# A change to a kernel

A Trainium2 kernel in raw Bass. Each change is traced through the code before it is run; then its result is given, and at the end why.

## The inputs

From the reference program:

~~~python
kernel_name = 'mk_conv_preact_d4_conv_nchw64_r2_ab813c'
~~~

The reference program's inputs, by name, type and shape:

~~~text
x: float32 [16, 32, 32, 32]
L0_conv_codebooks: float32 [8, 512, 32]
L1_conv_w_hidden: float32 [192, 32]
L1_conv_b_hidden: float32 [192]
L1_conv_w_dw: float32 [192, 3, 3]
L1_conv_b_dw: float32 [192]
L1_conv_w_proj: float32 [32, 64]
L1_conv_b_proj: float32 [32]
L1_conv_ln_w: float32 [64]
L1_conv_ln_b: float32 [64]
L2_conv_w_ud: float32 [32, 32, 9]
L2_conv_b_ud: float32 [32]
L2_conv_w_du: float32 [32, 32, 9]
L2_conv_b_du: float32 [32]
L2_conv_w_lr: float32 [32, 32, 9]
L2_conv_b_lr: float32 [32]
L2_conv_w_rl: float32 [32, 32, 9]
L2_conv_b_rl: float32 [32]
L3_conv_w_off: float32 [18, 32, 3, 3]
L3_conv_b_off: float32 [18]
L3_conv_g_gn_off: float32 [18]
L3_conv_b_gn_off: float32 [18]
L3_conv_w_dsc: float32 [32, 32, 9, 1]
L3_conv_b_dsc: float32 [32]
L3_conv_g_gn: float32 [32]
L3_conv_b_gn: float32 [32]
~~~

## The kernel

This version passes the check below. Parts that the changes do not touch are left out, as marked.

~~~python
from contextlib import ExitStack
import concourse.bass as bass
from concourse import mybir
F32 = mybir.dt.float32
BF16 = mybir.dt.bfloat16
F16 = mybir.dt.float16
U32 = mybir.dt.uint32
ALU = mybir.AluOpType
ACT = mybir.ActivationFunctionType
AX_X = mybir.AxisListType.X
P = 128
B, C, H, W = 16, 32, 32, 32
G = P // C
J = B // G
HW = H * W
BANK = 512
EPS = 1e-5
START = 1
NC, K = 8, 512
HALF = HW // 2
# ... lines 21 to 44 left out
def block_l0(nc, ps, X, io, const):
    ident16, iota, eps = const["ident16"], const["iota"], const["eps"]
    minus_iota, one, block_ones = const["minus_iota"], const["one"], const["block_ones"]
    with ExitStack() as ctx:
        def t(name, shape, dt=F32):
            return ctx.enter_context(nc.sbuf_tensor("l0_" + name, shape, dt))
        semaphores = []
        def sem(name):
            semaphores.append(ctx.enter_context(nc.semaphore("l0_" + name)))
            return semaphores[-1]
        res = t("res", [P, UNITS, HALF])
        stats = t("stats", [P, J, 2, 6])
        mv = t("mv", [P, J, 2])
        std = t("std", [P, J])
        rstd = t("rstd", [P, J])
# ... lines 60 to 88 left out
        s_in = sem("in")
# ... lines 90 to 115 left out
        s_off = sem("off_middle")
        s_product = sem("product")
        s_side = sem("side")
        s_sign = sem("sign")
        s_signed = sem("signed")
        s_out = sem("out")
        s_alone = sem("alone")
# ... lines 123 to 485 left out
PATCH = 8
PAIRS = H // PATCH
TOKT = HW // P
HID = 6 * C
QC = 2 * C
PADW = W + 2
TAPROWS = 3 * C + 4
PIX = PATCH * PATCH
PRODS = 4 + 4 * (PIX - 4) // 2
def block_l1(nc, ps, X, io, const):
    ident, eps = const["ident"], const["eps"]
    with ExitStack() as ctx:
        def t(name, shape, dt=F32):
            return ctx.enter_context(nc.sbuf_tensor("l1_" + name, shape, dt))
        semaphores = []
        def sem(name):
            semaphores.append(ctx.enter_context(nc.semaphore("l1_" + name)))
            return semaphores[-1]
        stats = t("stats", [P, J, 2, 6])
        mv = t("mv", [P, J, 2])
        std = t("std", [P, J])
        rstd = t("rstd", [P, J])
# ... lines 508 to 524 left out
        mean = t("mean", [P, TOKT])
# ... lines 526 to 533 left out
        s_in = sem("in")
# ... lines 535 to 538 left out
        s_xn = sem("xn")
# ... lines 540 to 556 left out
        s_out = sem("out")
        s_alone = sem("alone")
# ... lines 559 to 647 left out
            def quarter(j, prev, last):
                for g in range(G):
                    ahead = (g + 1, j) if g + 1 < G else None if last else (0, j + 1)
                    behind = (g - 1, j) if g else None if prev is None else (G - 1, prev)
                    dft(g, j, prev is None)
                    if ahead is not None:
                        conv(*ahead, (0, 1))
                    inverse(g, j)
                    if behind is not None:
                        turn(*behind)
                    if ahead is not None:
                        conv(*ahead, (2, 3))
                    if behind is not None:
                        project(*behind)
# ... lines 662 to 695 left out
            def quarter(j, prev, last):
                for g in range(G):
                    ahead = (g + 1, j) if g + 1 < G else None if last else (0, j + 1)
                    behind = (g - 1, j) if g else None if prev is None else (G - 1, prev)
                    for h in range(2):
                        act.wait_ge(s_dft, START + j * (4 * G) + (4 * g + h + 1))
                        act.wait_ge(s_prod, START + j * (2 * G) + (max(0, 2 * g - 1 + h) if g else 0))
                        nc.scalar.copy(qf[:, h, :], ps[0:PRODS, 2 + 2 * h, :]).then_inc(s_qf, 1)
                    if ahead is not None:
                        copy_qkv(*ahead, (0, 1))
                    if behind is not None:
                        copy_yt(*behind)
                    if ahead is not None:
                        copy_qkv(*ahead, (2,))
                    act.wait_ge(s_ln, START + j * (G * LN_STEPS) + (g * LN_STEPS + 4))
                    nc.scalar.activation(pstd[:], vsum[:], ACT.Sqrt, bias=eps[:],
                                         scale=1.0 / QC).then_inc(s_pstd, 1)
                    if ahead is not None:
                        copy_qkv(*ahead, (3,))
                    if g == 0 and prev is not None:
                        add_bias(prev)
                    if not last:
                        if g == 0:
                            for i in range(G):
                                act.wait_ge(s_xi[i], START + j * (16 * 3) + 16 * 3)
                        for n in range(3 * g, min(3 * g + 3, ACT_TAPS)):
                            lay_tap(nc.scalar.copy, n, j + 1).then_inc(s_xta, 1)
# ... lines 723 to 747 left out
        def _(dve):
            for i, js in enumerate((range(1), range(1, J))):
                for j in js:
                    for h in range(2):
                        at = j * HW + h * HALF
# ... lines 753 to 773 left out
            def add_output(j):
                xj = X[:, bass.ds(j * HW, HW)].rearrange("p (a r b c) -> p b a r c", r=PATCH, b=PAIRS, c=PATCH)
                for u in range(2):
                    dve.wait_ge(s_biased, START + j * 2 + (u + 1))
                    src = biased[:, u, :].rearrange("p (a x r c) -> p x a r c", x=2, r=PATCH, c=PATCH)
                    for x in range(2):
                        nc.vector.tensor_tensor(xj[:, 2 * u + x], xj[:, 2 * u + x], src[:, x],
                                                ALU.add).then_inc(s_out, 1)
            def quarter(j, prev, last):
# ... lines 783 to 822 left out
BLK = W // G
ROW = BLK + 2
SHIFTS = (-1, 0, 1)
STEPS = H - 1
DIRS = 4
def block_l2(nc, ps, X, io, const):
    ident, eps = const["ident"], const["eps"]
    with ExitStack() as ctx:
        def t(name, shape, dt=F32):
            return ctx.enter_context(nc.sbuf_tensor("l2_" + name, shape, dt))
        semaphores = []
        def sem(name):
            semaphores.append(ctx.enter_context(nc.semaphore("l2_" + name)))
            return semaphores[-1]
        stats = t("stats", [P, J, 2, 6])
        mv = t("mv", [P, J, 2])
        std = t("std", [P, J])
        rstd = t("rstd", [P, J])
        xn = t("xn", [P, J, HW])
        rows = t("rows", [P, H, B, ROW])
        columns = t("columns", [P, W, B, ROW])
        wt = t("wt", [P, DIRS, len(SHIFTS), P])
        bias = t("bias", [P, DIRS])
        s_in = sem("in")
# ... lines 847 to 849 left out
        s_xn = sem("xn")
# ... lines 851 to 854 left out
        s_out = sem("out")
# ... lines 856 to 867 left out
        def bank(turn, n, half):
# ... lines 869 to 873 left out
            first = 4 * BLK // 2 * half + n
            return z.rearrange("p (x b y) -> p x b y", x=BLK // 2, b=B), \
                columns[:, first:first + 4 * (BLK // 2 - 1) + 1:4, :, 1:1 + BLK]
        def leave(copy, e, turn, half, wait):
            wait(s_turned, START + 2 * turn + half + 1)
            for n in ((0, 1) if e == "dve" else (2, 3)):
                src, dst = bank(turn, n, half)
                copy(dst, src).then_inc(s_left[e], 1)
# ... lines 882 to 884 left out
        def _(sp):
            sp.dma_start(wt[:], io["l2_w"]).then_inc(s_in, 16)
            sp.dma_start(bias[:], io["l2_b"]).then_inc(s_in, 16)
            sp.wait_ge(s_in, START + 32)
        @block.gpsimd
        def _(pool):
            nc.gpsimd.memset(rows[:], 0.0).then_inc(s_border, 1)
            nc.gpsimd.memset(columns[:], 0.0).then_inc(s_border, 1)
        @block.tensor
        def _(pe):
# ... lines 895 to 898 left out
            for half in range(2):
                pe.wait_ge(s_xn, START + 2 * half + 2)
                for q in range(G):
                    for g in range(G):
                        image = xn[part(g), 2 * half:2 * half + 2].rearrange("p j (y x q) -> p q j y x", q=G, x=BLK)
                        mm = move(2 * g + half, g, q, image[:, q])
                mm.then_inc(s_turned, 1)
            for e in s_left:
                pe.wait_ge(s_left[e], START + 4)
            pe.wait_ge(s_in, START + 32)
            def step(d, i, parity, n):
# ... lines 910 to 914 left out
                for k, shift in enumerate(SHIFTS):
                    mm = pe.matmul(z, wt[:, d, k, :], line(d, previous(d, i), shift), start=False,
                                   stop=(k == len(SHIFTS) - 1))
                mm.then_inc(s_z, 1)
# ... lines 919 to 921 left out
            for half in range(2):
                for r in range(G):
                    for q in range(G):
                        at = 1 + BLK // 2 * half
                        mm = move(2 * q + half, q, r, rows[part(q), r::4, :, at:at + BLK // 2].rearrange("p y b x -> p x b y"))
                mm.then_inc(s_turned, 1)
# ... lines 928 to 932 left out
            for half in range(2):
                for g in range(G):
                    for r in range(G):
                        b = J * g + 2 * half
                        mm = move(2 * r + half, r, g, columns[part(r), :, b:b + 2, 1:1 + BLK].rearrange("p x j y -> p j y x"))
                mm.then_inc(s_turned, 1)
        @block.scalar
        def _(act):
            act.wait_ge(s_gn, START + 3 * J)
            nc.scalar.activation(std[:], mv[:, :, 1], ACT.Sqrt, bias=eps[:]).then_inc(s_std, 1)
            act.wait_ge(s_border, START + 2)
            for turn in range(2):
                for half in range(2):
                    leave(nc.scalar.copy, "act", turn, half, act.wait_ge)
        @block.vector
        def _(dve):
            dve.sem_inc(s_line, 1)
            for j in range(J):
                for h in range(2):
                    at = j * HW + h * HALF
                    nc.vector.bn_stats(stats[:, j, h, :], X[:, at:at + HALF]).then_inc(s_gn, 1)
            dve.wait_ge(s_gn, START + 2 * J)
            for j in range(J):
                nc.vector.bn_aggr(mv[:, j, :], stats[:, j]).then_inc(s_gn, 1)
            dve.wait_ge(s_std, START + 1)
            nc.vector.reciprocal(rstd[:], std[:]).then_inc(s_gn, 1)
            dve.wait_ge(s_gn, START + 3 * J + 1)
            for j in range(J):
                nc.vector.tensor_scalar(xn[:, j, :], X[:, j * HW:(j + 1) * HW], mv[:, j, 0:1], rstd[:, j:j + 1],
                                        ALU.subtract, ALU.mult).then_inc(s_xn, 1)
# ... lines 963 to 965 left out
            def step(d, i, parity, n):
# ... lines 967 to 969 left out
                nc.vector.scalar_tensor_tensor(out=row, in0=z, scalar=bias[:, d:d + 1], in1=row,
                                               op0=ALU.add, op1=ALU.max).then_inc(s_line, 1)
# ... lines 972 to 978 left out
                dve.wait_ge(s_left[e], START + 8)
            for d in range(2, DIRS):
                scan(dve, d, step)
            for half in range(2):
                dve.wait_ge(s_turned, START + 4 + half + 1)
                for r in range(G):
                    xj = X[:, HW * 2 * half:HW * (2 * half + 2)].rearrange("p (j y r x) -> p r j y x", j=2, r=G, x=W)
                    src = ps[:, 2 * r + half, :].rearrange("p (j y x) -> p j y x", j=2, x=W)
                    nc.vector.tensor_tensor(xj[:, r], xj[:, r], src, ALU.add).then_inc(s_out, 1)
            dve.wait_ge(s_out, START + 2 * G)
SNAKE = 9
MID = SNAKE // 2
# ... lines 991 to 1023 stand in the diff
        semaphores = []
        def sem(name):
            semaphores.append(ctx.enter_context(nc.semaphore("l3_" + name)))
            return semaphores[-1]
        xstats = t("xstats", [P, J, 2, 6])
        xmv = t("xmv", [P, J, 2])
        std = t("std", [P, J])
# ... lines 1031 to 1059 stand in the diff
        s_gavg = [sem("gavg_off"), sem("gavg_out")]
        s_gstd = [sem("gstd_off"), sem("gstd_out")]
        s_off = sem("off")
        s_cum = sem("cum")
# ... lines 1064 to 1086 stand in the diff
                    sp.dma_start(out[J * g + j].rearrange("c h w -> c (h w)"),
                                 X[C * g:C * g + C, HW * j:HW * (j + 1)]).then_inc(s_store, 16)
# ... lines 1089 to 1238 stand in the diff
        def _(pool):
# ... lines 1240 to 1264 stand in the diff
                for j in js:
                    for h in range(2):
                        at = j * HW + h * HALF
                        nc.vector.bn_stats(xstats[:, j, h, :], X[:, at:at + HALF]).then_inc(s_gn[i], 1)
                dve.wait_ge(s_gn[i], START + 2 * len(js))
                for j in js:
                    nc.vector.bn_aggr(xmv[:, j, :], xstats[:, j]).then_inc(s_gn[i], 1)
                dve.wait_ge(s_std, START + i + 1)
                nc.vector.reciprocal(rstd[:, js.start:js.stop], std[:, js.start:js.stop]).then_inc(s_gn[i], 1)
# ... lines 1274 to 1360 stand in the diff
def dft_matrices(np):
    y, x = np.divmod(np.arange(PIX), PATCH)
    fa, fb, fc, seen = [], [], [], set()
    for v in range(PATCH):
        for u in range(PATCH):
            if (v, u) in seen:
                continue
            mirror = (-v % PATCH, -u % PATCH)
            seen |= {(v, u), mirror}
            angle = 2 * np.pi * ((v * y + u * x) % PATCH) / PATCH
            re, im = np.cos(angle), -np.sin(angle)
            if mirror == (v, u):
# ... lines 1373 to 1379 left out
def lay_out(inputs, np):
# ... lines 1381 to 1383 left out
    a["codes"] = np.ascontiguousarray(books.reshape(NC, 2 * CHUNKS, P, C).transpose(2, 0, 1, 3))
# ... lines 1385 to 1408 left out
    taps = np.array([[inside[ky:ky + H, kx:kx + W] for ky in range(3)] for kx in range(3)] + [np.ones((3, H, W))])
# ... lines 1410 to 1428 left out
    a["l2_b"] = np.stack([np.tile(np.asarray(inputs["L2_conv_b_" + n]), G) for n in names], axis=1)
    def blocks(w, taps):
        m = np.zeros((G, C, taps, G, C), f)
        for g in range(G):
            m[g, :, :, g, 0:w.shape[0]] = w.transpose(1, 2, 0)
        return m.reshape(P, taps, P)
    def column(v):
        m = np.zeros((G, C), f)
        m[:, 0:len(v)] = v
        return m.reshape(P)
    g_in = {n: np.asarray(inputs["L3_conv_" + n]) for n in
            ("w_off", "b_off", "g_gn_off", "b_gn_off", "w_dsc", "b_dsc", "g_gn", "b_gn")}
    a["l3_w_off"] = blocks(g_in["w_off"][:OFFC].reshape(OFFC, C, 9), 9)
    a["l3_w_dsc"] = blocks(g_in["w_dsc"].reshape(C, C, SNAKE), SNAKE)
    a["l3_cols"] = np.stack([column(g_in["b_off"][:OFFC]), column(g_in["g_gn_off"][:OFFC]),
                             column(g_in["b_gn_off"][:OFFC]), column(g_in["b_dsc"]), column(g_in["g_gn"]),
                             column(g_in["b_gn"])], axis=1)
    sums = np.zeros((G, C, len(POINTS), G, C), f)
    for c, k in enumerate(POINTS):
        for i in range(k, MID) if k < MID else range(MID + 1, k + 1):
            for g in range(G):
                sums[g, i, c, g, :] = 1
# ... lines 1451 to 1456 stand in the diff
    with ExitStack() as ctx:
        def t(name, shape, dt=F32):
            return ctx.enter_context(nc.sbuf_tensor(name, shape, dt))
        X = t("X", [P, J * HW])
        ps = ctx.enter_context(nc.psum_tensor("ps", [P, 8, BANK], F32))
        const = {name: t("c_" + name, list(io[name].shape), io[name].dtype) for name in CONSTS}
        block_l0(nc, ps, X, io, const)
        block_l1(nc, ps, X, io, const)
        block_l2(nc, ps, X, io, const)
        block_l3(nc, ps, X, io, const, out)
def kernel(**inputs):
    import numpy as np
# ... lines 1469 to 1472 left out
    io = {n: nc.dram_tensor("in_" + n, a.shape, mybir.dt.from_np(a.dtype), kind="ExternalInput").ap()
          for n, a in arrays.items()}
    out = nc.dram_tensor("out", (B, C, H, W), F32, kind="ExternalOutput").ap()
    build_program(nc, io, out)
    r = run_bass_kernel_spmd(nc, [{"in_" + n: a for n, a in arrays.items()}], core_ids=[0])
    return r.results[0]["out"]
~~~

## The check

Each version is built for the chip and then run in the instruction-level simulator with its race detector on. The run must end, and the outputs must be finite and agree with the reference within bounds. A version can fail by a data race, a semaphore race, a deadlock, NaN or inf, wrong values, a read of memory that it has not written, or a refusal by the build. The simulator fills memory that was never written with NaN and refuses most reads of bytes that still belong to an earlier tile.

## Change 1, to the kernel above

~~~diff
--- before.py
+++ after.py
@@ -991,33 +991,27 @@
 EPITCH = W + 2 * MID
 OFFC = SNAKE + 1
 POINTS = [k for d in range(1, MID + 1) for k in (MID - d, MID + d)]
-ITEMS = [(k, m) for k in POINTS for m in range(abs(k - MID))]
-RING = 6
-OWN_SLOTS = (2, 3, 4, 5, 6, 7, 8, 9)
-AVERAGES = (0, 1)
-ACT_SLOTS = (1, 5, 7)
-DVE_PARTS = (1, 3, 5)
-CONV_SLOTS = {0: (0, 0, 5), 1: (0, 5, 9), 2: (1, 0, 5), 3: (1, 5, 9)}
-AVERAGES_OFF = (4, 5)
-ACT_OFF = (5, 9, 14, 16)
-DVE_OFF = (9, 11, 14)
-ADD_SLOT = 7
-def l3_schedule():
-    operands, used = [], {}
-    n = 0
-    while n < len(ITEMS):
-        k, m = ITEMS[n]
-        both = n + 1 < len(ITEMS) and ITEMS[n + 1][0] == k
-        operands.append((k, n, n + 1 if both else None))
-        used[n] = len(operands)
-        if both:
-            used[n + 1] = len(operands)
-        n += 2 if both else 1
-    return operands, used
+ITEMS = [(3, 0), (5, 0), (2, 0), (6, 0), (2, 1), (1, 0), (6, 1), (7, 0), (1, 1), (1, 2), (0, 0), (7, 1), (7, 2), (8, 0),
+         (0, 1), (0, 2), (0, 3), (8, 1), (8, 2), (8, 3)]
+NI, NP = len(ITEMS), len(POINTS)
+NT = 2 * NI
+PASSES = 2 * J
+ROWS = H // 2
+TERMS, SUMS, RAMPS, CUMS = 6, 6, 3, 2
+SIDE, CUM, RAMP, ACC = 0, 1, 3, 6
+PARTIALS = 2 * C
+FIRST_OF = [next(n for n, it in enumerate(ITEMS) if it[0] == k) for k in POINTS]
+LAST_OF = [max(n for n, it in enumerate(ITEMS) if it[0] == k) for k in POINTS]
+RAMP_OF = {}
+for _n, (_k, _m) in enumerate(ITEMS):
+    for _e in range(2):
+        if _m:
+            RAMP_OF[2 * _n + _e] = len(RAMP_OF)
+NR = len(RAMP_OF)
+TERM_OF = {q: t for t, q in RAMP_OF.items()}
+OWN = ((0, 1), (2, 3), (4, 5), (6, 7), (8,))
 def block_l3(nc, ps, X, io, const, out):
     eps = const["eps"]
-    operands, used = l3_schedule()
-    quads = [(n, n2) for _, n, n2 in operands if n2 is not None]
     with ExitStack() as ctx:
         def t(name, shape, dt=F32):
             return ctx.enter_context(nc.sbuf_tensor("l3_" + name, shape, dt))
@@ -1031,29 +1025,33 @@
         rstd = t("rstd", [P, J])
         xe = t("xe", [P, J, EPITCH, EPITCH])
         down = t("down", [P, J, EPITCH - 1, EPITCH])
+        bend = t("bend", [P, J, EPITCH - 2, EPITCH])
         w_off = t("w_off", [P, 9, P])
         w_dsc = t("w_dsc", [P, SNAKE, P])
-        sums = t("sums", [P, len(POINTS), P])
+        sums = t("sums", [P, NP, P])
         cols = t("cols", [P, 6])
         avg = t("avg", [P, 2, P])
         minus = t("minus", [P, MID])
+        stack = t("stack", [P, PARTIALS])
         raw = t("raw", [P, 2, HW])
         stats = t("stats", [P, 2, 2, 6])
         mv = t("mv", [P, 2, 2])
         gstat = t("gstat", [P, 2, 8])
-        off = t("off", [P, J * HW])
-        ramp = t("ramp", [P, 4, HW])
+        off = t("off", [P, 2, HW])
         y = t("y", [P, HW])
         xz = t("xz", [P, J, H + 2, PADW])
-        term = t("term", [P, 4, HW])
-        isum = t("isum", [P, RING, HW])
+        term = t("term", [P, TERMS, HALF])
+        isum = t("isum", [P, SUMS, HALF])
+        partial = t("partial", [P, 2, HALF])
         s_in = sem("in")
         s_border = sem("border")
         s_gn = [sem("gn_first"), sem("gn_rest")]
         s_std = sem("std")
-        s_xn = sem("xn")
+        s_xz = sem("xz")
+        s_xe = sem("xe")
         s_edge = sem("edge")
-        s_dy = sem("dy")
+        s_down = sem("down")
+        s_bend = sem("bend")
         s_conv = sem("conv")
         s_raw = [sem("raw_off"), sem("raw_out")]
         s_gs = [sem("gs_off"), sem("gs_out")]
@@ -1064,23 +1062,24 @@
         s_ramp = sem("ramp")
         s_term = sem("term")
         s_sum = sem("sum")
-        s_quad = sem("quad")
         s_used = sem("used")
+        s_partial = sem("partial")
+        s_joined = sem("joined")
         s_y = sem("y")
         s_out = sem("out")
         s_store = sem("store")
-        s_alone = sem("alone")
         GS = 9
-        NI, NO, NQ = len(ITEMS), len(operands), len(quads)
-        first = {k: next(n for n, it in enumerate(ITEMS) if it[0] == k) for k in POINTS}
+        LOADS3 = 7
+        def grid(ap):
+            return ap.rearrange("p (y x) -> p y x", x=W)
         prime(nc, semaphores)
         block = ctx.enter_context(nc.Block())
         @block.sync
         def _(sp):
-            for dst, name in ((w_off, "l3_w_off"), (w_dsc, "l3_w_dsc"), (sums, "l3_sums"), (cols, "l3_cols"),
-                              (avg, "l3_avg"), (minus, "l3_minus")):
+            for dst, name in ((w_off, "l3_w_off"), (avg, "l3_avg"), (cols, "l3_cols"), (sums, "l3_sums"),
+                              (minus, "l3_minus"), (w_dsc, "l3_w_dsc"), (stack, "l3_stack")):
                 sp.dma_start(dst[:], io[name]).then_inc(s_in, 16)
-            sp.wait_ge(s_in, START + 16 * 6)
+            sp.wait_ge(s_in, START + 16 * LOADS3)
             for j in range(J):
                 sp.wait_ge(s_out, START + j + 1)
                 for g in range(G):
@@ -1089,150 +1088,196 @@
             sp.wait_ge(s_store, START + 16 * G * J)
         @block.tensor
         def _(pe):
-            pe.wait_ge(s_in, START + 16 * 6)
+            pe.wait_ge(s_in, START + 16 * LOADS3)
             def group_average(norm, j, a):
-                pe.wait_ge(s_gs[norm], START + j * GS + (3 if a == 0 else 5))
-                pe.matmul(ps[:, 1 - norm, a:a + 1], avg[:, norm, :],
+                pe.wait_ge(s_gs[norm], START + j * GS + (3 if a == 0 else 6))
+                pe.matmul(ps[:, SIDE, a:a + 1], avg[:, norm, :],
                           mv[:, norm, 0:1] if a == 0 else gstat[:, norm, 1:2],
                           start=True, stop=True).then_inc(s_gavg[norm], 1)
-            def offset_conv(j, h, first_tap=0, end=9):
-                if first_tap == 0:
-                    pe.wait_ge(s_raw[0], START + j * 2 + (h + 1))
-                for n in range(first_tap, end):
+            def offset_conv(j, h, taps):
+                for n in taps:
                     ky, kx = divmod(n, 3)
-                    rows = xz[:, bass.ds(j, 1), ky + H // 2 * h:ky + H // 2 * (h + 1), kx:kx + W]
-                    mm = pe.matmul(ps[:, 1, :].rearrange("p (y x) -> p y x", x=W), w_off[:, n, :],
-                                   rows.rearrange("p j y x -> p (j y) x"),
+                    mm = pe.matmul(grid(ps[:, SIDE, :]), w_off[:, n, :],
+                                   xz[:, j, ky + ROWS * h:ky + ROWS * (h + 1), kx:kx + W],
                                    start=(n == 0), stop=(n == 8))
-                if end == 9:
+                if taps[-1] == 8:
                     mm.then_inc(s_conv, 1)
-            def running_sum(c, j):
-                if c >= 2:
-                    pe.wait_ge(s_ramp, START + j * (2 * NI) + 2 * (first[POINTS[c - 2]] + abs(POINTS[c - 2] - MID)))
-                for h in range(2):
-                    mm = pe.matmul(ps[:, 2 + 2 * (c % 2) + h, :], sums[:, c, :],
-                                   off[:, bass.ds(j * HW + h * HALF, HALF)], start=True, stop=True)
-                mm.then_inc(s_cum, 1)
-            def quarter(j, prev, last):
-                def own_rows(k):
-                    for h in range(2):
-                        rows = xe[:, bass.ds(j, 1), MID + H // 2 * h:MID + H // 2 * (h + 1), k:k + W]
-                        if k == 0:
-                            pe.wait_ge(s_raw[1], START + j * 2 + h)
-                        pe.matmul(ps[:, 6 + h, :].rearrange("p (y x) -> p y x", x=W), w_dsc[:, k, :],
-                                  rows.rearrange("p j y x -> p (j y) x"),
-                                  start=(k == 0), stop=False, skip_group_check=True)
-                running_sum(2, j)
-                own_rows(0)
-                done = 3
-                for q, (k, n, n2) in enumerate(operands):
-                    if not last and q >= NO - 2:
-                        c = q - (NO - 2)
-                        pe.wait_ge(s_ramp, START + j * (2 * NI) + 2 * (NI if c == 1 else first[POINTS[-1]]))
-                        pe.wait_ge(s_off, START + j + 2)
-                        running_sum(c, j + 1)
-                    c = POINTS.index(k)
-                    while done < min(c + 3, len(POINTS)):
-                        running_sum(done, j)
-                        done += 1
-                    if n2 is None:
-                        pe.wait_ge(s_sum, START + j * NI + (n + 1))
-                    else:
-                        pe.wait_ge(s_quad, START + j * NQ + (quads.index((n, n2)) + 1))
-                    for h in range(2):
-                        mm = pe.matmul(ps[:, 6 + h, :], w_dsc[:, k, :],
-                                       isum[:, n % RING, HALF * h:HALF * (h + 1)],
-                                       start=False, stop=(q == NO - 1), skip_group_check=True)
-                    mm.then_inc(s_used, 1)
-                    if prev is not None and q in AVERAGES:
-                        group_average(1, prev, AVERAGES.index(q))
-                    if q in OWN_SLOTS:
-                        own_rows(1 + OWN_SLOTS.index(q))
-                    if not last and q in CONV_SLOTS:
-                        offset_conv(j + 1, *CONV_SLOTS[q])
-                    if not last and q in AVERAGES_OFF:
-                        group_average(0, j + 1, AVERAGES_OFF.index(q))
-            pe.wait_ge(s_xn, START + 1)
+            def running_sum(p, c):
+                j, h = divmod(p, 2)
+                n = p * NP + c
+                if c == 0:
+                    pe.wait_ge(s_off, START + j + 1)
+                if n >= CUMS:
+                    before, point = divmod(n - CUMS, NP)
+                    pe.wait_ge(s_term, START + before * NT + 2 * FIRST_OF[point] + 2)
+                    if LAST_OF[point] > FIRST_OF[point]:
+                        pe.wait_ge(s_ramp, START + before * NR + RAMP_OF[2 * LAST_OF[point] + 1] + 1)
+                pe.matmul(ps[:, CUM + n % CUMS, :], sums[:, c, :], off[:, j % 2, HALF * h:HALF * (h + 1)],
+                          start=True, stop=True).then_inc(s_cum, 1)
+            def accumulate(operands, first, last):
+                for q, (k, values) in enumerate(operands):
+                    for r in range(2):
+                        rows = slice(PARTIALS * r, PARTIALS * (r + 1))
+                        mm = pe.matmul(grid(ps[PARTIALS * q:PARTIALS * (q + 1), ACC + r, :]), w_dsc[rows, k, rows],
+                                       values(rows), start=first, stop=last, skip_group_check=True)
+                return mm
+            def terms(p, i):
+                pe.wait_ge(s_sum, START + p * NI + 2 * i + 2)
+                if i == 0 and p:
+                    pe.wait_ge(s_partial, START + 2 * p)
+                operands = [(ITEMS[n][0], lambda rows, b=(p * NI + n) % SUMS: grid(isum[rows, b, :]))
+                            for n in (2 * i, 2 * i + 1)]
+                accumulate(operands, i == 0, i == NI // 2 - 1).then_inc(s_used, 1)
+            def own_rows(p, o):
+                j, h = divmod(p, 2)
+                at = MID + ROWS * h
+                accumulate([(k, lambda rows, k=k: xe[rows, j, at:at + ROWS, k:k + W]) for k in OWN[o]], False, False)
+            def join(p):
+                pe.wait_ge(s_partial, START + 2 * p + 2)
+                for r in range(2):
+                    mm = pe.matmul(ps[PARTIALS * r:PARTIALS * (r + 1), SIDE, :], stack[:], partial[:, r, :],
+                                   start=True, stop=True, skip_group_check=True)
+                mm.then_inc(s_joined, 1)
+            pe.wait_ge(s_xz, START + 1)
             for h in range(2):
-                offset_conv(0, h)
-            pe.wait_ge(s_xn, START + 2 * J)
+                if h:
+                    pe.wait_ge(s_raw[0], START + h)
+                offset_conv(0, h, range(9))
+            pe.wait_ge(s_raw[0], START + 2)
             for a in range(2):
                 group_average(0, 0, a)
-            pe.wait_ge(s_off, START + 1)
-            pe.wait_ge(s_edge, START + 4 * J)
-            running_sum(0, 0)
-            running_sum(1, 0)
-            quarter(0, None, False)
-            with pe.Fori(0, J - 2) as prev:
-                quarter(prev + 1, prev, False)
-            quarter(J - 1, J - 2, True)
+            for c in range(CUMS):
+                running_sum(0, c)
+            pe.wait_ge(s_edge, START + 4)
+            for p in range(PASSES):
+                j, h = divmod(p, 2)
+                for i in range(NI // 2):
+                    for c in range(CUMS, NP):
+                        if max(LAST_OF[c - CUMS] // 2 - 1, 0) == i:
+                            running_sum(p, c)
+                    if p + 1 < PASSES:
+                        for c in range(CUMS):
+                            if LAST_OF[NP - CUMS + c] // 2 - 1 == i:
+                                running_sum(p + 1, c)
+                    terms(p, i)
+                    if h == 0 and i == 0 and j:
+                        pe.wait_ge(s_edge, START + 4 * (j + 1))
+                    if i in (4, 5, 6, 7, 8):
+                        own_rows(p, i - 4)
+                    if h == 0 and j:
+                        if i == 1:
+                            join(p - 1)
+                        if i == 3:
+                            group_average(1, j - 1, 0)
+                        if i == 4:
+                            group_average(1, j - 1, 1)
+                    if h == 0 and j + 1 < J and 5 <= i < 8:
+                        if i == 5:
+                            pe.wait_ge(s_xz, START + j + 2)
+                            if j:
+                                pe.wait_ge(s_gstd[1], START + j)
+                            else:
+                                pe.wait_ge(s_gstd[0], START + 1)
+                        offset_conv(j + 1, 0, range(3 * (i - 5), 3 * (i - 4)))
+                    if h == 1 and j + 1 < J:
+                        if i < 3:
+                            if i == 0:
+                                pe.wait_ge(s_raw[0], START + 2 * (j + 1) + 1)
+                            offset_conv(j + 1, 1, range(3 * i, 3 * (i + 1)))
+                        if i == 4:
+                            group_average(0, j + 1, 0)
+                        if i == 5:
+                            group_average(0, j + 1, 1)
+                    if h == 1 and i == 7:
+                        if j + 1 < J:
+                            pe.wait_ge(s_gstd[0], START + j + 2)
+                        else:
+                            pe.wait_ge(s_gstd[1], START + j)
+                        join(p - 1)
+            pe.wait_ge(s_raw[1], START + PASSES - 1)
+            join(PASSES - 1)
             for a in range(2):
                 group_average(1, J - 1, a)
         @block.scalar
         def _(act):
-            for norm in range(2):
-                act.sem_inc(s_raw[norm], 1)
             for i, js in enumerate((range(1), range(1, J))):
                 act.wait_ge(s_gn[i], START + 3 * len(js))
                 nc.scalar.activation(std[:, js.start:js.stop], xmv[:, js.start:js.stop, 1], ACT.Sqrt,
                                      bias=eps[:]).then_inc(s_std, 1)
-            act.wait_ge(s_in, START + 16 * 6)
+            act.wait_ge(s_in, START + 16 * LOADS3)
             def copy_raw(norm, j, h):
                 if norm == 0:
                     act.wait_ge(s_conv, START + j * 2 + (h + 1))
-                    if h == 0:
+                    if j and h == 0:
                         act.wait_ge(s_off, START + j)
-                elif h == 0:
-                    act.wait_ge(s_used, START + j * NO + NO)
-                nc.scalar.activation(raw[:, norm, HALF * h:HALF * (h + 1)],
-                                     ps[:, 6 + h if norm else 1, :], ACT.Identity,
+                else:
+                    act.wait_ge(s_joined, START + j * 2 + (h + 1))
+                    if j and h == 0:
+                        act.wait_ge(s_y, START + j)
+                nc.scalar.activation(raw[:, norm, HALF * h:HALF * (h + 1)], ps[:, SIDE, :], ACT.Identity,
                                      bias=cols[:, 3 * norm:3 * norm + 1]).then_inc(s_raw[norm], 1)
             def group_std(norm, j):
                 act.wait_ge(s_gavg[norm], START + j * 2 + 2)
-                nc.scalar.activation(gstat[:, norm, 2:3], ps[:, 1 - norm, 1:2], ACT.Sqrt,
+                nc.scalar.activation(gstat[:, norm, 2:3], ps[:, SIDE, 1:2], ACT.Sqrt,
                                      bias=eps[:]).then_inc(s_gstd[norm], 1)
             def offsets(j):
                 act.wait_ge(s_gs[0], START + j * GS + GS)
-                nc.scalar.activation(off[:, bass.ds(j * HW, HW)], raw[:, 0, :], ACT.Tanh,
+                if j >= 2:
+                    act.wait_ge(s_cum, START + (2 * j - 2) * NP)
+                nc.scalar.activation(off[:, j % 2, :], raw[:, 0, :], ACT.Tanh,
                                      bias=gstat[:, 0, 5:6], scale=gstat[:, 0, 4:5]).then_inc(s_off, 1)
             def output(j):
                 act.wait_ge(s_gs[1], START + j * GS + GS)
+                if j:
+                    act.wait_ge(s_out, START + j)
                 nc.scalar.activation(y[:], raw[:, 1, :], ACT.Relu, bias=gstat[:, 1, 5:6],
                                      scale=gstat[:, 1, 4:5]).then_inc(s_y, 1)
+            def copy_partial(p):
+                act.wait_ge(s_used, START + (p + 1) * (NI // 2))
+                if p:
+                    act.wait_ge(s_joined, START + p)
+                for r in range(2):
+                    nc.scalar.copy(partial[:, r, :], ps[:, ACC + r, :]).then_inc(s_partial, 1)
             for h in range(2):
                 copy_raw(0, 0, h)
             group_std(0, 0)
             offsets(0)
-            def quarter(j, prev, last):
+            for p in range(PASSES):
+                j, h = divmod(p, 2)
                 for n, (k, m) in enumerate(ITEMS):
-                    c = POINTS.index(k)
-                    act.wait_ge(s_cum, START + j * len(POINTS) + (c + 1))
-                    for e, sign in enumerate((1.0, -1.0)):
-                        act.wait_ge(s_term, START + j * (2 * NI) + max(0, 2 * n + e - 3))
-                        b = 2 + 2 * (c % 2)
-                        nc.scalar.activation(ramp[:, (2 * n + e) % 4, :],
-                                             ps[:, b:b + 2, :].rearrange("p b f -> p (b f)"), ACT.Relu,
-                                             bias=minus[:, m:m + 1], scale=sign).then_inc(s_ramp, 1)
-                    if prev is not None:
-                        if n == ACT_SLOTS[0]:
-                            for h in range(2):
-                                copy_raw(1, prev, h)
-                        if n == ACT_SLOTS[1]:
-                            group_std(1, prev)
-                        if n == ACT_SLOTS[2]:
-                            output(prev)
-                    if not last and n in ACT_OFF[:2]:
-                        copy_raw(0, j + 1, ACT_OFF.index(n))
-                    if not last and n == ACT_OFF[2]:
-                        group_std(0, j + 1)
-                    if not last and n == ACT_OFF[3]:
-                        offsets(j + 1)
-            quarter(0, None, False)
-            with act.Fori(0, J - 2) as prev:
-                quarter(prev + 1, prev, False)
-            quarter(J - 1, J - 2, True)
-            for h in range(2):
-                copy_raw(1, J - 1, h)
+                    if m:
+                        c = POINTS.index(k)
+                        act.wait_ge(s_cum, START + p * NP + (c + 1))
+                        act.wait_ge(s_term, START + p * NT + 2 * FIRST_OF[c] + 2)
+                        for e, sign in enumerate((1.0, -1.0)):
+                            q = p * NR + RAMP_OF[2 * n + e]
+                            if q >= RAMPS:
+                                before, of = divmod(q - RAMPS, NR)
+                                act.wait_ge(s_term, START + before * NT + TERM_OF[of] + 1)
+                            nc.scalar.activation(ps[:, RAMP + q % RAMPS, :], ps[:, CUM + (p * NP + c) % CUMS, :],
+                                                 ACT.Relu, bias=minus[:, m:m + 1], scale=sign).then_inc(s_ramp, 1)
+                    if n == 0 and p:
+                        copy_partial(p - 1)
+                    if h == 0 and j:
+                        if n == 3:
+                            copy_raw(1, j - 1, 1)
+                        if n == 10:
+                            group_std(1, j - 1)
+                        if n == 13:
+                            output(j - 1)
+                    if h == 0 and j + 1 < J and n == 18:
+                        copy_raw(0, j + 1, 0)
+                    if h == 1 and j + 1 < J:
+                        if n == 7:
+                            copy_raw(0, j + 1, 1)
+                        if n == 13:
+                            group_std(0, j + 1)
+                        if n == 15:
+                            offsets(j + 1)
+                    if h == 1 and n == 17:
+                        copy_raw(1, j, 0)
+            copy_partial(PASSES - 1)
+            copy_raw(1, J - 1, 1)
             group_std(1, J - 1)
             output(J - 1)
         @block.gpsimd
@@ -1240,25 +1285,46 @@
             nc.gpsimd.memset(xz[:, 0], 0.0).then_inc(s_border, 1)
             nc.gpsimd.memset(xz[:, 1:], 0.0).then_inc(s_border, 1)
             a, b = MID, MID + W
-            with pool.Fori(0, J) as j:
-                image = xe[:, bass.ds(j, 1)].rearrange("p j y x -> p (j y) x")
+            def extend(j):
+                image = xe[:, j]
                 edges = [(image[:, a:b, 0:a], image[:, a:b, a:a + 1].to_broadcast([P, H, MID])),
                          (image[:, a:b, b:], image[:, a:b, b - 1:b].to_broadcast([P, H, MID])),
                          (image[:, 0:a, :], image[:, a:a + 1, :].to_broadcast([P, MID, EPITCH])),
                          (image[:, b:, :], image[:, b - 1:b, :].to_broadcast([P, MID, EPITCH]))]
-                pool.wait_ge(s_xn, START + j * 2 + 2)
-                pool.sem_inc(s_alone, 1)
+                pool.wait_ge(s_xe, START + j + 1)
                 for i, (dst, src) in enumerate(edges):
                     if i == 2:
                         pool.wait_ge(s_edge, START + j * 4 + 2)
-                        pool.sem_inc(s_alone, 1)
                     nc.gpsimd.tensor_copy(dst, src).then_inc(s_edge, 1)
-            with pool.Fori(0, J) as j:
+            def slope(j):
+                pool.wait_ge(s_edge, START + j * 4 + 4)
+                nc.gpsimd.tensor_tensor(down[:, j], xe[:, j, 1:, :], xe[:, j, :-1, :],
+                                        ALU.subtract).then_inc(s_down, 1)
+            def bow(j):
+                pool.wait_ge(s_down, START + j + 1)
+                nc.gpsimd.tensor_tensor(bend[:, j], down[:, j, 1:, :], down[:, j, :-1, :],
+                                        ALU.subtract).then_inc(s_bend, 1)
+            for j in range(J):
+                extend(j)
+                if j == 0:
+                    slope(0)
+                    bow(0)
+            for p in range(PASSES):
+                j, h = divmod(p, 2)
                 for n in range(NI):
-                    pool.wait_ge(s_term, START + j * (2 * NI) + (2 * n + 2))
-                    pool.wait_ge(s_used, START + j * NO + (used[n - RING] if n >= RING else 0))
-                    nc.gpsimd.tensor_tensor(isum[:, n % RING, :], term[:, 2 * n % 4, :],
-                                            term[:, (2 * n + 1) % 4, :], ALU.subtract).then_inc(s_sum, 1)
+                    pool.wait_ge(s_term, START + p * NT + (2 * n + 2))
+                    it = p * NI + n
+                    if it >= SUMS:
+                        pool.wait_ge(s_used, START + (it - SUMS) // 2 + 1)
+                    t0 = (p * NT + 2 * n) % TERMS
+                    nc.gpsimd.tensor_tensor(isum[:, it % SUMS, :], term[:, t0, :], term[:, t0 + 1, :],
+                                            ALU.add).then_inc(s_sum, 1)
+                    if j + 1 < J and n == 3:
+                        slope(j + 1) if h == 0 else bow(j + 1)
+                    if h == 0 and j and n == 17:
+                        pool.wait_ge(s_y, START + j)
+                        xj = X[:, (j - 1) * HW:j * HW]
+                        nc.gpsimd.tensor_tensor(xj, xj, y[:], ALU.add).then_inc(s_out, 1)
         @block.vector
         def _(dve):
             for i, js in enumerate((range(1), range(1, J))):
@@ -1274,87 +1340,92 @@
                 dve.wait_ge(s_gn[i], START + 3 * len(js) + 1)
                 dve.wait_ge(s_border, START + i + 1)
                 for j in js:
-                    for dst in (xz[:, j, 1:H + 1, 1:W + 1], xe[:, j, MID:MID + H, MID:MID + W]):
-                        nc.vector.tensor_scalar(dst, X[:, j * HW:(j + 1) * HW].rearrange("p (y x) -> p y x", x=W),
-                                                xmv[:, j, 0:1], rstd[:, j:j + 1], ALU.subtract,
-                                                ALU.mult).then_inc(s_xn, 1)
-            dve.wait_ge(s_in, START + 16 * 6)
-            def group_norm(norm, j, parts=(0, 1, 2)):
-                def after(n):
-                    dve.wait_ge(s_gs[norm], START + j * GS + n)
+                    for dst, done in ((xz[:, j, 1:H + 1, 1:W + 1], s_xz), (xe[:, j, MID:MID + H, MID:MID + W], s_xe)):
+                        nc.vector.tensor_scalar(dst, grid(X[:, j * HW:(j + 1) * HW]), xmv[:, j, 0:1],
+                                                rstd[:, j:j + 1], ALU.subtract, ALU.mult).then_inc(done, 1)
+            dve.wait_ge(s_in, START + 16 * LOADS3)
+            def moments(norm, j, h):
+                dve.wait_ge(s_raw[norm], START + j * 2 + (h + 1))
+                nc.vector.bn_stats(stats[:, norm, h, :], raw[:, norm, HALF * h:HALF * (h + 1)]).then_inc(s_gs[norm], 1)
+                if h == 1:
+                    dve.wait_ge(s_gs[norm], START + j * GS + 2)
+                    nc.vector.bn_aggr(mv[:, norm, :], stats[:, norm]).then_inc(s_gs[norm], 1)
+            def spread_of(norm, j):
                 g = gstat[:, norm, :]
-                mean, var = ps[:, 1 - norm, 0:1], mv[:, norm, 1:2]
-                if 0 in parts:
-                    for h in range(2):
-                        dve.wait_ge(s_raw[norm], START + j * 2 + (h + 2))
-                        nc.vector.bn_stats(stats[:, norm, h, :],
-                                           raw[:, norm, HALF * h:HALF * (h + 1)]).then_inc(s_gs[norm], 1)
-                    after(2)
-                    dve.sem_inc(s_alone, 1)
-                    nc.vector.bn_aggr(mv[:, norm, :], stats[:, norm]).then_inc(s_gs[norm], 1)
-                if 1 in parts:
-                    dve.wait_ge(s_gavg[norm], START + j * 2 + 1)
-                    nc.vector.tensor_tensor(g[:, 0:1], mv[:, norm, 0:1], mean, ALU.subtract).then_inc(s_gs[norm], 1)
-                    after(4)
-                    nc.vector.scalar_tensor_tensor(out=g[:, 1:2], in0=g[:, 0:1], scalar=g[:, 0:1], in1=var,
-                                                   op0=ALU.mult, op1=ALU.add).then_inc(s_gs[norm], 1)
-                if 2 in parts:
-                    dve.wait_ge(s_gstd[norm], START + j + 1)
-                    nc.vector.reciprocal(g[:, 3:4], g[:, 2:3]).then_inc(s_gs[norm], 1)
-                    after(6)
-                    nc.vector.tensor_tensor(g[:, 4:5], g[:, 3:4], cols[:, 3 * norm + 1:3 * norm + 2],
-                                            ALU.mult).then_inc(s_gs[norm], 1)
-                    after(7)
-                    nc.vector.tensor_tensor(g[:, 6:7], g[:, 4:5], mean, ALU.mult).then_inc(s_gs[norm], 1)
-                    after(8)
-                    nc.vector.tensor_tensor(g[:, 5:6], cols[:, 3 * norm + 2:3 * norm + 3], g[:, 6:7],
-                                            ALU.subtract).then_inc(s_gs[norm], 1)
-            with dve.Fori(0, J) as j:
-                image = xe[:, bass.ds(j, 1)].rearrange("p j y x -> p (j y) x")
-                dve.wait_ge(s_edge, START + j * 4 + 4)
-                nc.vector.tensor_tensor(down[:, bass.ds(j, 1)].rearrange("p j y x -> p (j y) x"),
-                                        image[:, 1:, :], image[:, :-1, :], ALU.subtract).then_inc(s_dy, 1)
-            group_norm(0, 0)
-            dve.wait_ge(s_dy, START + J)
-            def add_output(j):
-                xj = X[:, bass.ds(j * HW, HW)]
-                dve.wait_ge(s_y, START + j + 1)
-                nc.vector.tensor_tensor(xj, xj, y[:], ALU.add).then_inc(s_out, 1)
-            def quarter(j, prev, last):
-                rows = down[:, bass.ds(j, 1)].rearrange("p j y x -> p (j y) x")
-                def add_quad(i):
-                    n, n2 = quads[i]
-                    dve.wait_ge(s_sum, START + j * NI + (n2 + 1))
-                    nc.vector.tensor_tensor(isum[:, n % RING, :], isum[:, n % RING, :],
-                                            isum[:, n2 % RING, :], ALU.add).then_inc(s_quad, 1)
-                added = 0
+                dve.wait_ge(s_gavg[norm], START + j * 2 + 1)
+                nc.vector.tensor_scalar(g[:, 7:8], ps[:, SIDE, 0:1], -1.0, None, ALU.mult).then_inc(s_gs[norm], 1)
+                dve.wait_ge(s_gs[norm], START + j * GS + 4)
+                nc.vector.tensor_scalar(g[:, 0:1], mv[:, norm, 0:1], g[:, 7:8], None, ALU.add).then_inc(s_gs[norm], 1)
+                dve.wait_ge(s_gs[norm], START + j * GS + 5)
+                nc.vector.tensor_scalar(g[:, 1:2], g[:, 0:1], g[:, 0:1], mv[:, norm, 1:2],
+                                        ALU.mult, ALU.add).then_inc(s_gs[norm], 1)
+            def gain_of(norm, j):
+                g = gstat[:, norm, :]
+                dve.wait_ge(s_gstd[norm], START + j + 1)
+                nc.vector.reciprocal(g[:, 3:4], g[:, 2:3]).then_inc(s_gs[norm], 1)
+                dve.wait_ge(s_gs[norm], START + j * GS + 7)
+                nc.vector.tensor_scalar(g[:, 4:5], g[:, 3:4], cols[:, 3 * norm + 1:3 * norm + 2], None,
+                                        ALU.mult).then_inc(s_gs[norm], 1)
+                dve.wait_ge(s_gs[norm], START + j * GS + 8)
+                nc.vector.tensor_scalar(g[:, 5:6], g[:, 4:5], g[:, 7:8], cols[:, 3 * norm + 2:3 * norm + 3],
+                                        ALU.mult, ALU.add).then_inc(s_gs[norm], 1)
+            for h in range(2):
+                moments(0, 0, h)
+            spread_of(0, 0)
+            gain_of(0, 0)
+            for p in range(PASSES):
+                j, h = divmod(p, 2)
                 for n, (k, m) in enumerate(ITEMS):
-                    for e, at in enumerate((MID + m, MID - m - 1)):
-                        q = 2 * n + e
-                        dve.wait_ge(s_ramp, START + j * (2 * NI) + (q + 1))
-                        dve.wait_ge(s_sum, START + j * NI + max(0, n - 1))
-                        nc.vector.scalar_tensor_tensor(
-                            out=term[:, q % 4, :].rearrange("p (y x) -> p y x", x=W),
-                            in0=ramp[:, q % 4, :].rearrange("p (y x) -> p y x", x=W), scalar=1.0,
-                            in1=rows[:, at:at + H, k:k + W], op0=ALU.min, op1=ALU.mult).then_inc(s_term, 1)
-                    while added < NQ and quads[added][1] <= n - 2:
-                        add_quad(added)
-                        added += 1
-                    if prev is not None and n in DVE_PARTS:
-                        group_norm(1, prev, (DVE_PARTS.index(n),))
-                    if prev is not None and n == ADD_SLOT:
-                        add_output(prev)
-                    if not last and n in DVE_OFF:
-                        group_norm(0, j + 1, (DVE_OFF.index(n),))
-                while added < NQ:
-                    add_quad(added)
-                    added += 1
-            quarter(0, None, False)
-            with dve.Fori(0, J - 2) as prev:
-                quarter(prev + 1, prev, False)
-            quarter(J - 1, J - 2, True)
-            group_norm(1, J - 1)
-            add_output(J - 1)
+                    c = POINTS.index(k)
+                    if n == 0 and h == 0:
+                        dve.wait_ge(s_down, START + j + 1)
+                    if n == ITEMS.index((2, 1)) and h == 0:
+                        dve.wait_ge(s_bend, START + j + 1)
+                    for e in range(2):
+                        q = p * NT + 2 * n + e
+                        if m == 0:
+                            dve.wait_ge(s_cum, START + p * NP + (c + 1))
+                        else:
+                            dve.wait_ge(s_ramp, START + p * NR + RAMP_OF[2 * n + e] + 1)
+                        if q >= TERMS:
+                            dve.wait_ge(s_sum, START + (q - TERMS) // 2 + 1)
+                        dst = grid(term[:, q % TERMS, :])
+                        if m == 0:
+                            at = MID - e + ROWS * h
+                            nc.vector.scalar_tensor_tensor(
+                                out=dst, in0=grid(ps[:, CUM + (p * NP + c) % CUMS, :]), scalar=0.0,
+                                in1=down[:, j, at:at + ROWS, k:k + W], op0=ALU.min if e else ALU.max,
+                                op1=ALU.mult).then_inc(s_term, 1)
+                        else:
+                            at = MID + (-m if e else m) - 1 + ROWS * h
+                            nc.vector.scalar_tensor_tensor(
+                                out=dst, in0=grid(ps[:, RAMP + (p * NR + RAMP_OF[2 * n + e]) % RAMPS, :]), scalar=1.0,
+                                in1=bend[:, j, at:at + ROWS, k:k + W], op0=ALU.mult,
+                                op1=ALU.mult).then_inc(s_term, 1)
+                    if h == 0 and j:
+                        if n == 4:
+                            moments(1, j - 1, 1)
+                        if n == 8:
+                            spread_of(1, j - 1)
+                        if n == 11:
+                            gain_of(1, j - 1)
+                    if h == 0 and j + 1 < J and n == 19:
+                        moments(0, j + 1, 0)
+                    if h == 1 and j + 1 < J:
+                        if n == 8:
+                            moments(0, j + 1, 1)
+                        if n == 11:
+                            spread_of(0, j + 1)
+                        if n == 14:
+                            gain_of(0, j + 1)
+                    if h == 1 and n == 18:
+                        moments(1, j, 0)
+            moments(1, J - 1, 1)
+            spread_of(1, J - 1)
+            gain_of(1, J - 1)
+            dve.wait_ge(s_y, START + J)
+            xj = X[:, (J - 1) * HW:J * HW]
+            nc.vector.tensor_tensor(xj, xj, y[:], ALU.add).then_inc(s_out, 1)
             dve.wait_ge(s_out, START + J)
 CONSTS = ["ident", "ident16", "iota", "eps", "minus_iota", "one", "block_ones", "part_mask", "minus_tiny"]
 INPUTS = len(CONSTS) + 1
@@ -1451,6 +1522,7 @@
     a["l3_sums"] = sums.reshape(P, len(POINTS), P)
     at = np.arange(P)
     a["l3_avg"] = np.stack([(at[:, None] // n == at[None, :] // n).astype(f) / f(n) for n in (2, 4)], axis=1)
+    a["l3_stack"] = np.tile(np.eye(PARTIALS, dtype=f), (2, 1))
     a["l3_minus"] = np.tile(-np.arange(MID, dtype=f)[None], (P, 1))
     return {n: np.ascontiguousarray(v) for n, v in a.items()}
 def build_program(nc, io, out):
~~~

### Trace

1. The diff, hunk by hunk.
   - Constants: ITEMS becomes a hand-ordered list of 20, with FIRST_OF, LAST_OF and RAMP_OF. PSUM banks become SIDE=0, CUM=1–2, RAMP=3–5, ACC=6–7.
   - Buffers: `bend`, `stack` and `partial` are added, `off` shrinks to two images, `ramp` leaves SBUF, and `term` and `isum` become six half-image slots each.
   - Semaphores: `s_xz`, `s_xe`, `s_down`, `s_bend`, `s_partial` and `s_joined` replace `s_xn`, `s_dy`, `s_quad` and `s_alone`.
   - Sync: a seventh load.
   - PE: eight unrolled passes of ten `i` steps, using 64-row tiles and `join`.
   - ACT: ramps go PSUM to PSUM, and `copy_partial` is new.
   - Pool: `slope`, `bow`, sums, and the output add for j<3.
   - DVE: terms read PSUM, and the group norm is split in three.
   - Host: `l3_stack` is added.

2. Derived numbers. J=4, so PASSES=8. POINTS is [3,5,2,6,1,7,0,8] and NP=8. From ITEMS, FIRST_OF = [0,1,2,3,5,7,10,13] and LAST_OF = [0,1,4,6,9,12,16,19]. Twelve items have m>0 (4,6,8,9,11,12,14–19), so NR=24. Item 4, (2,1), owns ramps 0 and 1.

3. Space. Per partition, `xe`, `down` and `bend` take 25600+24960+24320 bytes, `xz` 18496, `term` and `isum` 24576, `raw`, `off`, `y` and `partial` 24576, the weights and sums 13312, and X 16384. That is about 172 KB plus small tiles, well under the roughly 208 KiB that is usable.

4. Operand legality. `ps[:, RAMP + ...]` is written by ACT as fp32 and read as `in0` by DVE with `in1` in SBUF, so there is one PSUM tensor input. Pool touches only `isum`, `term`, `xe`, `down`, `bend`, X and `y`. These are legal.

5. Row tiles in ACC. Could two row tiles write one bank together, which the Trainium skill's PSUM page calls a collision? `accumulate` sends rows 64r to bank `ACC + r`, so each bank sees one row tile. The two `q` values write partitions 0–63 and 64–127, separate quadrants, so neither start flag clears the other's bits. `stack[:]` with K=128 adds the halves of `partial`, and each output lands in its own quadrants.

6. CUM and RAMP reuse. ACT ramps wait for `s_term` at `2 * FIRST_OF[c] + 2`, so the m=0 DVE reads of the bank are over. `running_sum` waits for the same terms and for the last ramp of the point that held the bank. A ramp bank is rewritten only after the term that read it, through `TERM_OF[of] + 1`. No unordered pair appears here.

7. SIDE in the early passes. `offset_conv(1, 0)` in pass 0 waits for `s_gstd[0]` at START+1. The conv of half 1 in pass 1 waits for `s_raw[0]` at START+3. `join(0)` at i=7 of pass 1 waits for `s_gstd[0]` at START+2. Taps of one conv are never split by another SIDE write.

8. When does PE issue sums? For c=2..7, the step is `max(LAST_OF[c - CUMS] // 2 - 1, 0)`: c=2 and c=3 at i=0, c=4 at i=1 (4//2−1), c=5 at i=2, c=6 at i=3, c=7 at i=5. The next pass's c=0 and c=1 come at i=7 and i=8. All precede `terms(p, i)` in that step.

9. Pass 0 liveness. At i=1 the sum c=4 waits for ramp 2, and ACT reaches item 4 with nothing in front of it (`n == 0 and p` is false). At n=18 ACT waits for `s_conv` START+3, given at PE i=7. PE i=7 needs only ramps up to item 16, so ACT can proceed. PE i=8 needs item 19, after that copy.

10. Pass 1 liveness. ACT n=0 does `copy_partial(0)`, whose `s_used` target START+10 is met by pass 0. At n=7 ACT waits for conv completion at PE i=2, where sum c=5 needs ramps through item 6, already issued. The group std at n=13 needs averages at i=4 and 5. DVE supplies moments after n=8 and spread after n=11; PE i=5 needs ramps through item 12, issued before. At n=17 ACT waits for `join(0)` at PE i=7, which needs item 16 and `offsets(1)` from n=15. This pass closes.

11. Pass 2 (j=1, h=0), ACT. After items 0–3, none of which has m>0, `if n == 3: copy_raw(1, j - 1, 1)` runs. It executes `act.wait_ge(s_joined, START + j * 2 + (h + 1))` with j=0, h=1, so the target is START+2. Only `join(0)` has run so far, leaving START+1. Until `join(1)`, ACT cannot reach n=4, where pass 2's first ramps are issued.

12. Pass 2, PE. `join(p - 1)` = `join(1)` stands under `if i == 1`, after the sums of that step and after `terms(p, 1)`. The sum at i=1 is `running_sum(2, 4)`: n=2·8+4=20, divmod(18, 8) gives before=2, point=2. LAST_OF 4 exceeds FIRST_OF 2, so PE waits for `s_ramp` at START + 2·24 + RAMP_OF[9] + 1 = START+50.

13. Could that count already be there? Passes 0 and 1 issue 24 ramps each, START+48. The missing two are exactly item 4 of pass 2, both behind the ACT wait of step 11. Only that activation increments `s_ramp`.

14. Could `join(1)` be issued some other way? The other join sites are `h == 1 and i == 7` and the final `join(PASSES - 1)`; both are later on PE. PE is held at its wait before them, and no other engine increments `s_joined`. So ACT waits for PE's join, and PE waits for ACT's ramp. The cycle does not depend on timing.

15. The rest, briefly. Pool edges read rows a and b−1 only after `s_edge` at j·4+2. `bow` follows `s_down`. Reuse of `isum` waits for `(it - SUMS) // 2 + 1`, which matches ten `s_used` increments per pass. `gstat` counts come to nine with 3, 6 and 9 as the marks that PE and ACT use.

16. Weighing. Passes 0 and 1 show no unordered access, unwritten read or illegal operand, so nothing is found that would be met earlier. In pass 2, ACT's wait for START+2 on `s_joined` precedes the ramps that PE demands as START+50 on `s_ramp` before its join. The forecast is a certain hang in pass 2.

Verdict before the run: it deadlocks (chance of passing: 3 in 100).

### Result

The version deadlocked.

~~~text
DeadlockException: Deadlock detected!
simulate(): machine quiescent with 34 timeline(s) still parked — deadlock:
  Core 0: PE waits for ACT, ACT waits for PE.
  The program has branches, so an instruction said to be still to come may never run.
  Core 0: PE is stuck at I-12675 (Matmult, kernel.py:1115): l3_ramp (Sem207) is 49 and must be >= 51. ACT I-13480 (Activation, kernel.py:1257) would add 1, but comes 2 instructions after I-13476, where ACT is stuck; 143 more instructions would add to it.
  Core 0: ACT is stuck at I-13476 (Activation, kernel.py:1217): l3_joined
~~~

## Trying a fix

Steps 11 to 14 found this cycle. With START=1, the message's l3_ramp 49 and 51 are PE's START+48 and START+50; ACT stands at `act.wait_ge(s_joined, ...)`, its numbers cut off. Item 4's two ramps must precede `copy_raw(1, j - 1, 1)`; DVE's moments also follow item 4, so that slot suffices.

~~~diff
--- before.py
+++ after.py
@@ -1260,5 +1260,5 @@
                         copy_partial(p - 1)
                     if h == 0 and j:
-                        if n == 3:
+                        if n == 4:
                             copy_raw(1, j - 1, 1)
                         if n == 10:
~~~

Item 4's ramps raise `s_ramp` to START+50, PE reaches `join(1)`, and ACT then copies before DVE's `moments`. Traced onward, PE i=3 needs ramps through item 9, which need only item 8's first term, before `spread_of`. The averages, `gain_of` and `output` close likewise, as do the odd passes and pass 6. No count or space changes. The risk is a race or wrong values that the hang concealed in later passes; none was found. Chance of passing: 85 in 100.

The patched version passed the check.

The run confirms that ACT's copy after item 4 ends the stall and that no other check fails behind it; the patched version was not run on a chip. The patch cures the cycle and weakens no wait. It gives up only one slot: ACT waits for `s_joined` after item 4's ramps. Placing `join(p - 1)` under `i == 0`, ahead of the sum, would be another place to mend; no run tested it.

## Why change 1 failed

Two in-order streams must not each wait for a count that the other supplies later. Before the change, `copy_raw` for the output norm waited at `h == 0` for `s_used` at START+j·NO+NO, which PE reached in the previous quarter, so it needed nothing from PE's current one. The new `join` made it depend on the current pass. Real semaphores carry the same waits, so a chip would hang too (not run); the Trainium skill's page on debugging hangs lists unsatisfiable waits as a cause.

The trace in hindsight. The forecast was right. Steps 11 to 13 decided it, and step 14 closed the other join sites. One detail is wrong: step 4 says that Pool touches only the tiles it lists, but Pool's two memsets also write `xz`. That tile lies in SBUF, so the step's conclusion stands. The failing run alone left the race and PSUM findings of steps 5 to 7 untested beyond the stall; the patched version ran through all the passes with those lines unchanged and passed.

To carry over. When side work is slotted by hand into unrolled per-engine loops, check each slot's wait against the main-loop work that the same engine issues only afterwards: here a copy slotted before the ramps that PE's stream needed ahead of the join.
